# A change to a kernel

A Trainium2 kernel in raw Bass. Each change is traced through the code before it is run; then its result is given, and at the end why.

## The inputs

From the reference program:

~~~python
kernel_name = 'mk_adaln_attn_ffn_d1_seqx_r4_2db937'
~~~

The reference program's inputs, by name, type and shape:

~~~text
x: float32 [32, 64, 1024]
cond_128: float32 [32, 128]
fside_S_0: float32 [64]
L0_cond_W0: float32 [128, 128]
L0_cond_b0: float32 [128]
L0_cond_W1: float32 [128, 128]
L0_cond_b1: float32 [128]
L0_cond_W2: float32 [128, 8]
L0_cond_b2: float32 [8]
L0_cond_weight: float32 [8, 64, 64, 1]
L0_cond_bias_k: float32 [8, 64]
L0_attn_w_attn: float32 [3072, 1024]
L0_attn_w_proj: float32 [1024, 1024]
L0_attn_adapter_wte: float32 [10, 1024]
L0_attn_gating: float32 [1]
L0_cond2_weight: float32 [64, 16, 9]
L0_cond2_c_weight: float32 [64, 128]
L0_ffn_W_base: float32 [1024, 1024]
L0_ffn_b_base: float32 [1024]
L0_ffn_W_router: float32 [8, 1024]
L0_ffn_A: float32 [8, 16, 1024]
L0_ffn_B: float32 [8, 1024, 16]
~~~

## The kernel

This version passes the check below. Parts that the changes do not touch are left out, as marked.

~~~python
from contextlib import ExitStack
import numpy as np
import concourse.bass as bass
from concourse import mybir
F32 = mybir.dt.float32
F32R = mybir.dt.float32r
U32 = mybir.dt.uint32
ALU = mybir.AluOpType
ACT = mybir.ActivationFunctionType
AX = mybir.AxisListType.X
ds = bass.ds
P = 128
NB, NC, L = 32, 64, 1024
TOK = NB * NC
HD = 32
GH = P // HD
NG = L // P
UT = 512
NU = TOK // UT
UB = UT // NC
UP = UB // 2
KC = L // P
NP = NB // 2
NA = 10
# ... lines 25 to 28 left out
KW = 2 * NC + 2 * NA
PH = 8
CONV = NC // CG
NF = L + NE * RANK + NE
# ... lines 33 to 36 left out
Q_, K_, V_ = 0, 1, 2
# ... lines 38 to 40 left out
def wait(eng, sem, value):
    if not isinstance(value, int) or value > 0:
        eng.wait_ge(sem, value)
def split_passes(hi_l, lo_l, hi_r, lo_r):
    return ((hi_l, hi_r), (hi_l, lo_r), (lo_l, hi_r))
class Space:
    def __init__(self, nc, prefix, at):
        self.nc, self.prefix, self.at = nc, prefix, at
# ... lines 49 to 55 left out
def mixing(nc, ctx, d, psum, z, z_f, z_raw, ctx_dram, aggb_dram, first_weights, places):
    wst, whi, wlo, whi_f, w_first, w_hi, w_lo = first_weights
    tiny_at, small_at, aggT_at, x_at, aggb_at = places
    bank = [psum[:, 512 * i:512 * (i + 1)] for i in range(8)]
    small_bank, turned_bank, agg_psum = bank[7], bank[3], bank[5:7]
    def sem(name):
        return ctx.enter_context(nc.semaphore(name))
    sb = Space(nc, "m", tiny_at).take
    mlp = sb("mlp", [P, sum(MLP_COLS)])
    condT, w0, b0, w1, b1, w2, cwT = split_columns(mlp, MLP_COLS)
# ... lines 66 to 72 stand in the diff
    attT = sb("attT", [NM, NB])
    biask = sb("biask", [NM, NC])
    aggb_rows = sb("aggb_rows", [NB, NC])
    sb = Space(nc, "m", small_at).take
    mix = sb("mix", [P, sum(MIX_COLS)])
    mixw, pick = split_columns(mix, MIX_COLS)
    h0 = sb("h0", [P, NB])
# ... lines 80 to 85 stand in the diff
    aggb = [Space(nc, "m", at).take(f"aggb{u}", [P, UT]) for u, at in enumerate(aggb_at)]
    mlp_in = sem("m_mlp_in")
    consts = sem("m_consts")
    ones_set = sem("m_ones_set")
    ctx_mm = sem("m_ctx_mm")
    ctx_set = sem("m_ctx_set")
    ctx_out = sem("m_ctx_out")
    cleared = sem("m_cleared")
# ... lines 94 to 97 left out
    att_turned = sem("m_att_turned")
    att_spread = sem("m_att_spread")
    attT_copied = sem("m_attT_copied")
# ... lines 101 to 106 stand in the diff
    x_in = [sem(f"m_x_in{j}") for j in range(NX)]
    z_mm = sem("m_z_mm")
    z_sum = sem("m_z_sum")
    z_hi = sem("m_z_hi")
    z_lo = sem("m_z_lo")
    NCONST = 5
    HALVES = ((0, UP), (UP, NP))
    def slot_bank(i, half):
        return bank[(0, 1, 2, 4)[2 * (i % 2) + half]]
# ... lines 116 to 122 left out
    class Sync:
        def load_x(sp, i):
            if i >= NX:
                sp.wait_ge(z_mm, i - NX + 1)
            sp.dma_start(xbuf[i % NX][:], d["x"][2 * i:2 * i + 2].rearrange("b c l -> (b c) l")).then_inc(x_in[i % NX], 16)
        def load_w(sp, x):
            sp.dma_start(wst[:, :, x, :], d["wqkvT"][0][:, :, x, :]).then_inc(w_first[x], 16)
        def begin(sp):
# ... lines 131 to 134 left out
            sp.dma_start(ident[:], d["ident"][0:NB, 0:NB]).then_inc(consts, 16)
            sp.dma_start(biask[:], d["biask"]).then_inc(consts, 16)
            Sync.load_x(sp, 0)
            Sync.load_w(sp, K_)
            Sync.load_x(sp, 1)
            sp.wait_ge(ctx_set, 1)
# ... lines 141 to 153 stand in the diff
            pe.matmul(small_bank[:, 0:NB], w0, condT, start=True, stop=True).then_inc(mlp_mm, 1)
            pe.matmul(turned_bank[0:NB, 2 * NB:2 * NB + NC], condT, cwT, start=True, stop=True).then_inc(ctx_mm, 1)
            pe.wait_ge(mlp_act, 1)
            pe.matmul(small_bank[:, 64:64 + NB], w1, h0[:], start=True, stop=True).then_inc(mlp_mm, 1)
# ... lines 158 to 160 left out
            pe.matmul(small_bank[0:NB, 128:128 + NM], h1[:], w2, start=True, stop=False)
            pe.matmul(small_bank[0:NB, 128:128 + NM], ones[0:1, 0:NB], b2[:], start=False, stop=True).then_inc(mlp_mm, 1)
            pe.wait_ge(soft, 5)
            pe.matmul(turned_bank[:, 0:NB], att_wide[:].rearrange("b o k -> b (o k)"), ident[:], start=True, stop=True
                      ).then_inc(att_turned, 1)
            pe.wait_ge(attT_copied, 1)
            pe.matmul(small_bank[0:NB, 256:256 + NC], attT[:], biask[:], start=True, stop=True).then_inc(aggb_mm, 1)
            pe.wait_ge(att_spread, 1)
            for n in range(OB):
                for b in range(2):
                    mm = pe.matmul(agg_psum[n // 2][NC * b:NC * (b + 1), 256 * (n % 2):256 * (n % 2 + 1)],
                                   mixw[:, n * NC:(n + 1) * NC], att_sel[:, b, :, :].rearrange("p o i -> p (o i)"),
# ... lines 173 to 178 stand in the diff
            pe.wait_ge(x_in[i % NX], 16 * (i // NX + 1))
            wait(pe, z_sum, i - 1)
            for c in range(KC):
                mm = pe.matmul(slot_bank(i, c // 4)[:, (c % 4) * P:(c % 4 + 1) * P], xbuf[i % NX][:, c * P:(c + 1) * P],
                               aggT[:, i, :, :].rearrange("p b o -> p (b o)"), start=True, stop=True)
            mm.then_inc(z_mm, 1)
    class Scalar:
        def begin(act):
            for n, (h, b) in enumerate(((h0, b0), (h1, b1))):
                act.wait_ge(mlp_mm, n + 1)
                act.activation(h[:], small_bank[:, 64 * n:64 * n + NB], ACT.Gelu, bias=b[:, 0:1]).then_inc(mlp_act, 1)
            act.wait_ge(soft, 2)
            act.activation(att[:], att[:], ACT.Exp).then_inc(soft_exp, 1)
# ... lines 192 to 197 stand in the diff
            act.wait_ge(cleared, 1)
# ... lines 199 to 204 stand in the diff
        def high(act, i):
            act.wait_ge(z_sum, i + 1)
            act.activation(z_place(z, i, 0), raw_place(i), ACT.Copy).then_inc(z_hi, 1)
    class Vector:
        def begin(dve):
            dve.memset(ones[:], 1.0).then_inc(ones_set, 1)
            dve.wait_ge(consts, 16 * NCONST)
            dve.wait_ge(ctx_mm, 1)
            dve.tensor_tensor(ctx_bias[:], turned_bank[0:NB, 2 * NB:2 * NB + NC], fside[:], ALU.add).then_inc(ctx_set, 1)
            dve.wait_ge(mlp_mm, 3)
            dve.reduce_max(stat[:, 0:1], small_bank[0:NB, 128:128 + NM], AX).then_inc(soft, 1)
            dve.wait_ge(soft, 1)
            dve.tensor_scalar(att[:], small_bank[0:NB, 128:128 + NM], stat[:, 0:1], None, ALU.subtract).then_inc(soft, 1)
# ... lines 218 to 222 left out
            dve.tensor_scalar(att_wide[:], att[:].rearrange("b (a k) -> b a k", a=1).broadcast_to([NB, P // NM, NM]),
                              stat[:, 2:3], None, ALU.mult).then_inc(soft, 1)
            dve.wait_ge(att_turned, 1)
            dve.wait_ge(attT_copied, 1)
            dve.tensor_tensor(
                att_sel[:],
# ... lines 229 to 234 stand in the diff
            for i0, i1 in HALVES:
                for b in range(2):
                    agg_copy(dve.tensor_copy, 1, b, i0, i1).then_inc(agg_copied[1], 1)
        def weight_lo(dve, x):
            dve.wait_ge(w_hi[x], 1)
            dve.tensor_tensor(wlo[:, :, x, :], wst[:, :, x, :], whi_f[:, :, x, :], ALU.subtract).then_inc(w_lo[x], 1)
        def add(dve, i):
            dve.wait_ge(z_mm, i + 1)
            dve.wait_ge(aggb_in[i // UP], 16)
            bias = aggb[i // UP][:, i % UP * P:(i % UP + 1) * P].rearrange("p (a t) -> p a t", a=1)
            if i % 2 == 0:
                dve.tensor_tensor(raw_place(i), psum[:, 0:1024].rearrange("p (c t) -> p c t", t=P),
                                  bias.broadcast_to([P, KC, P]), ALU.add).then_inc(z_sum, 1)
            else:
                for half in range(2):
                    add = dve.tensor_tensor(raw_place(i)[:, 4 * half:4 * half + 4, :],
                                            slot_bank(i, half).rearrange("p (c t) -> p c t", t=P),
                                            bias.broadcast_to([P, 4, P]), ALU.add)
                add.then_inc(z_sum, 1)
        def low(dve, i):
            dve.wait_ge(z_hi, i + 1)
            dve.tensor_tensor(z_place(z, i, 1), raw_place(i), z_place(z_f, i, 0), ALU.subtract).then_inc(z_lo, 1)
    def clear(pool):
        pool.memset(aggT[:], 0.0).then_inc(cleared, 1)
    return (Sync, clear, Tensor, Scalar, Vector), ctx_out, z_mm, z_sum, z_lo
def program(nc, d, psum, z, zbase, y_dram, x1_dram, ctx_dram, aggb_dram, weights, out):
    wst, whi, wlo, whi_f, w_first, w_in, w_hi, w_lo = weights
    bank = [psum[:, 512 * i:512 * (i + 1)] for i in range(8)]
    with ExitStack() as ctx:
        def sem(name):
            return ctx.enter_context(nc.semaphore(name))
# ... lines 266 to 274 left out
        wfhi = [front.take(f"wfhi{i}", [P, NF], F32R) for i in range(KC - 1)]
        front.at = zbase + NU * Z
        wf_raw = [front.take(f"wf_raw{i}", [P, NF]) for i in range(KC)]
        wflo = [alias(f"wflo{i}", raw, [P, NF]) for i, raw in enumerate(wf_raw)]
        wfhi.append(front.take(f"wfhi{KC - 1}", [P, NF], F32R))
        yst = over.take("yst", [P, KC, P])
        yhi = over.take("yhi", [P, KC, P], F32R)
        ylo = over.take("ylo", [P, KC, P], F32R)
        xt = over.take("xt", [P, L])
        x1 = over.take("x1", [P, L])
        x1b = over.take("x1b", [P, L])
        osb = over.take("osb", [P, L])
# ... lines 287 to 292 stand in the diff
        wte2 = adapters.take("wte2", [P, KC * 2 * NA + P - 2 * NA], F32R)
        wte2_parts = wte2[:, 0:KC * 2 * NA].rearrange("p (c b a) -> p c b a", b=2, a=NA)
        adapters.at = max(adapters.at, front.at)
        both = Space(nc, "", adapters.at)
        ident = both.take("ident", [P, P])
        bbase = both.take("bbase", [P, L])
        toep = both.take("toep", [P, CONV, 2, P])
        iota = both.take("iota", [P, NE])
        x8 = both.take("x8", [P, 2 * CONV, L // PH + 1])
        attn = Space(nc, "a", both.at)
        sb = attn.take
        kbd = sb("kbd", [P, UB, KW])
        kbd_pad = sb("kbd_pad", [P, UB * (2 * 2 * NC - KW)])
        qr = sb("qr", [P, UT])
# ... lines 307 to 314 left out
        vbd = sb("vbd", [P, UP, 2, 2, 2 * HD])
        prob = [sb(f"prob{t}", [P, 8, NC]) for t in range(2)]
        pT = [sb(f"pT{t}", [P, UP, P]) for t in range(2)]
# ... lines 318 to 331 left out
        NCTX = 2
        ctxb = [sb(f"ctxb{i}", [P, P]) for i in range(NCTX)]
        pairs = Space(nc, "f", both.at)
# ... lines 335 to 340 stand in the diff
        hwTlo = sb("hwTlo", [P, P], F32R)
        lg = sb("lg", [P, NE])
        top = sb("top", [P, 8])
# ... lines 344 to 346 left out
        loraB = sb("loraB", [P, L])
        loraBhi = sb("loraBhi", [P, L], F32R)
        loraBlo = sb("loraBlo", [P, L], F32R)
        assert attn.at <= nc.sbuf_usable_end and pairs.at <= nc.sbuf_usable_end
        bS, bY, bQ, bK, bV = bank[0:4], bank[4], bank[5], bank[6], bank[7]
        bAT, bPT, bAD = bS[0], bS[1:3], bS[3]
        SW = 2 * P
# ... lines 354 to 356 left out
        bF, bC, bP, bT = psum[:, 0:3 * 512], psum[:, 3 * 512:5 * 512], psum[:, 5 * 512:7 * 512], psum[:, 7 * 512:8 * 512]
        CW = 388
        cuts = [(512 * i, CW * i, min(CW * (i + 1), NF)) for i in range(3)]
        HID = 512 * 2 + L - 2 * CW
        consts = sem("a_consts")
        cleared = sem("a_cleared")
        wte_hi = sem("a_wte_hi")
        wte_lo = sem("a_wte_lo")
        mm_done = {Q_: sem("a_q_mm"), K_: sem("a_k_mm"), V_: sem("a_v_mm")}
        turned = {Q_: sem("a_q_turned"), K_: sem("a_k_turned")}
        rotated = {Q_: sem("a_q_rotated"), K_: sem("a_k_rotated")}
# ... lines 368 to 371 left out
        vbd_set = sem("a_vbd_set")
# ... lines 373 to 383 left out
        ashifted = sem("a_ashifted")
# ... lines 385 to 401 left out
        y_copied = sem("a_y_copied")
        y_out = sem("a_y_out")
        NCONST, NCLEAR, NFCONST = 10, 4, 3
# ... lines 405 to 412 left out
        ctxb_in = [sem(f"f_ctxb_in{i}") for i in range(NCTX)]
        y_in = sem("f_y_in")
        y_hi = sem("f_y_hi")
# ... lines 416 to 421 stand in the diff
        loraB_in = sem("f_loraB_in")
        x8_in = sem("f_x8_in")
        conv_mm = sem("f_conv_mm")
        conv_set = sem("f_conv_set")
        c_hi = sem("f_c_hi")
        c_lo = sem("f_c_lo")
        ffn_mm = sem("f_ffn_mm")
# ... lines 429 to 434 left out
        lora_lo = sem("f_lora_lo")
        hwT_hi = sem("f_hwT_hi")
        hwT_set = sem("f_hwT_set")
# ... lines 438 to 443 stand in the diff
            return t.manual_sbuf_range[0]
        parts, ctx_out, z_mm, z_sum, z_lo = mixing(
# ... lines 446 to 452 stand in the diff
        def first(g, u):
            return isinstance(g, int) and g == 0 and u == 0
        def last(g):
            return isinstance(g, int) and g == NG - 1
        def refill(g, u):
            return u == NU - 1 and not last(g)
# ... lines 459 to 472 stand in the diff
                sp.dma_start(dst[:], d[src]).then_inc(fconsts, 16)
            def store_y(g, u):
                sp.wait_ge(y_copied, NU * g + u + 1)
# ... lines 476 to 479 left out
            def load_ctx(p):
                if p >= NCTX:
                    sp.wait_ge(conv_set, 2 * (p - NCTX + 1))
                sp.dma_start(ctxb[p % NCTX][:], ctx_dram[:, ds(p * P, P)].broadcast_to([P, P])).then_inc(ctxb_in[p % NCTX], 16)
# ... lines 484 to 486 left out
            def load_x(p):
                wait(sp, x1_set, p)
                sp.dma_start(xt[:], d["x"][ds(p * 2, 2)].rearrange("b c l -> (b c) l")).then_inc(x_in, 16)
            def early(u):
                if u == 1:
                    sp.wait_ge(mm_done[V_], NU * (NG - 1) + 1)
                    for c in range(KC):
                        sp.dma_start(wp_raw[:, c, :], d["wprojT"][c]).then_inc(wp_in, 16)
                if u == NU - 1:
                    sp.wait_ge(mm_done[V_], NU * NG - 1)
                    sp.wait_ge(y_out, 16 * (NU * (NG - 1) + 1))
# ... lines 498 to 515 left out
            def put_aside(p):
                sp.wait_ge(x1_set, p + 1)
                sp.dma_start(x1_dram[ds(p, 1)].rearrange("a t l -> (a t) l"), x1[:]).then_inc(x1_out, 16)
            def spread(p):
                sp.wait_ge(x1_out, 16 * (p + 1))
                wait(sp, conv_mm, 2 * p)
                for f in range(PH):
                    q, u = (f - TAPS // 2) % PH, int(f < TAPS // 2)
# ... lines 524 to 529 stand in the diff
            for n in range(NG * NU):
                unit_step(n // NU, n % NU)
            for i in range(2, KC - 1):
                sp.wait_ge(mm_done[V_], NU * NG)
# ... lines 534 to 536 left out
            load_x(1)
            spread(0)
            sp.wait_ge(proj_mm, 2)
            load_wf(KC - 1)
            store_y(NG - 1, NU - 1)
# ... lines 542 to 544 left out
            def pair_step(p, ahead):
                if ahead >= 2:
# ... lines 547 to 553 stand in the diff
                    put_aside(p + 2)
                    spread(p + 2)
# ... lines 556 to 570 stand in the diff
                pool.tensor_tensor(x1b[:].rearrange("p (m q) -> p q m", q=PH), x1[:].rearrange("p (q m) -> p q m", q=PH),
                                   bbase[:].rearrange("p (m q) -> p q m", q=PH), ALU.add).then_inc(x1b_set, 1)
            def pair_step(p, ahead):
                if ahead >= 1:
                    add_bias(p + 1)
            pool.wait_ge(aprobs, 2 * NG * NU)
            add_bias(0)
            for p in range(NP):
                pair_step(p, min(3, NP - 1 - p))
        @block.tensor
        def _(pe):
            mix_tensor.begin(pe)
            def attend_scores(m, groups):
                pe.wait_ge(rotated[Q_], m + 1)
# ... lines 585 to 587 left out
                wait(pe, ashifted, m)
                pe.wait_ge(akbd_set, groups)
                pe.wait_ge(avs_set, groups)
                for s in range(UP):
                    for b in range(2):
                        for t in range(2):
                            heads = slice(2 * HD * t, 2 * HD * (t + 1))
                            at = (s % 2) * SW
                            mm = pe.matmul(bS[2 * t + s // 2][NC * b:NC * b + NC, at:at + KW],
                                           qr[heads, (2 * s + b) * NC:(2 * s + b + 1) * NC],
                                           kbd[heads, 2 * s + b, :], start=True, stop=True)
                            if s == UP - 1 and b == 1:
                                mm.then_inc(scores, 1)
# ... lines 601 to 613 left out
            def attend_values(m, groups):
                y = y_bank(m)
                pe.wait_ge(aT_copied, m + 1)
                pe.wait_ge(avbd_set, groups)
                wait(pe, y_copied, m)
                pe.matmul(y[:], avbd[:], aT[:], start=True, stop=True)
                pe.wait_ge(vbd_set, m + 1)
                pe.wait_ge(pT_copied, 2 * m + 2)
                for s in range(UP):
                    for b in range(2):
                        for hp in range(2):
                            mm = pe.matmul(y[2 * HD * hp:2 * HD * (hp + 1), (2 * s + b) * NC:(2 * s + b + 1) * NC],
                                           vbd[:, s, b, hp, :], pT[hp][:, s, NC * b:NC * b + NC],
                                           start=False, stop=True, skip_group_check=True)
                mm.then_inc(y_mm, 1)
# ... lines 629 to 632 left out
            def project_chunk(x, dst, g, u, c):
# ... lines 634 to 637 left out
                for i, (w, zs) in enumerate(split_passes(whi, wlo, z[:, u, 0, c, :], z[:, u, 1, c, :])):
                    mm = pe.matmul(dst, w[:, c, x, :], zs,
# ... lines 640 to 650 left out
            def project_adapter(g, n):
                pe.wait_ge(wte_lo, 1)
                pe.wait_ge(w_lo[V_], g + 1)
                wait(pe, ashifted, n)
                for c in range(KC):
                    for i, w in enumerate((whi, wlo)):
                        mm = pe.matmul(bAD[:, 0:2 * P], wte2[:, c * 2 * NA:c * 2 * NA + P],
                                       w[:, c, K_:V_ + 1, :].rearrange("p x c -> p (x c)"),
                                       start=(c == 0 and i == 0), stop=(c == KC - 1 and i == 1))
                mm.then_inc(akv_mm, 1)
            def unit_step(g, u):
# ... lines 662 to 671 left out
                wait(pe, turned[Q_], n)
                project_qkv(Q_, bQ, g, u)
# ... lines 674 to 677 left out
                wait(pe, vbd_set, n)
                project_qkv(V_, bV, g, u)
                if att:
                    attend_values(n - 1, groups)
# ... lines 682 to 694 stand in the diff
            def convolve(p):
                pe.wait_ge(x8_in, 16 * PH * (p + 1))
                wait(pe, conv_set, 2 * p)
                for b in range(2):
                    for g in range(CONV):
                        for j in range(2):
                            o = 512 * b + P * g
                            mm = pe.matmul(bC[:, o:o + P], x8[:, CONV * b + g, j:j + P], toep[:, g, j, :],
                                           start=(j == 0), stop=(j == 1))
                    mm.then_inc(conv_mm, 1)
            def last_layer(p, columns, c):
                if isinstance(p, int) and p == 0:
# ... lines 707 to 713 stand in the diff
                        at, n0, n1 = cuts[k]
                        mm = pe.matmul(bF[:, at:at + n1 - n0], a[:, c, :], w[c][:, n0:n1],
                                       start=(c == 0 and i == 0), stop=(c == KC - 1 and i == 2))
                        if c == KC - 1 and i == 2 and k == 2:
                            mm.then_inc(hidden_mm, 1)
                        if c == KC - 1 and i == 2 and k == 1:
                            mm.then_inc(ffn_mm, 1)
            def turn_hidden(p):
# ... lines 722 to 738 stand in the diff
                for i in range(AHEAD):
                    mix_tensor.mix(pe, i)
                pe.wait_ge(z_lo, UP)
                i = AHEAD
                for x, dst in ((K_, bK), (Q_, bQ), (V_, bV)):
                    for c in range(KC):
                        project_chunk(x, dst, 0, 0, c)
                        if c % 2 and i < NP:
                            mix_tensor.mix(pe, i)
                            i += 1
                    if x == Q_:
                        project_adapter(0, 0)
            first_step()
            for n in range(1, NG * NU):
                unit_step(n // NU, n % NU)
            m = NG * NU - 1
            pe.wait_ge(turned[Q_], NG * NU)
            pe.wait_ge(turned[K_], NG * NU)
# ... lines 757 to 792 stand in the diff
        def _(act):
            mix_scalar.begin(act)
            for i in range(UP):
# ... lines 796 to 802 stand in the diff
            mix_scalar.weight_hi(act, V_)
            for i in range(UP + 3, NP - 5):
                mix_scalar.high(act, i)
            def split_hi(x, g, n):
                act.wait_ge(w_in, 16 * g)
                wait(act, mm_done[x], n)
                if x != Q_:
                    wait(act, akv_mm, g)
                act.activation(whi[:, :, x, :], wst[:, :, x, :], ACT.Copy).then_inc(w_hi[x], 1)
            def attend_exp(m):
                for t in range(2):
                    act.wait_ge(shifted, 2 * m + t + 1)
                    act.activation(prob[t][:], prob[t][:], ACT.Exp, scale=SCALE).then_inc(exped, 1)
                act.wait_ge(ashifted, m + 1)
                act.activation(atmp[:], atmp[:], ACT.Exp, scale=ASCALE).then_inc(aexped, 1)
            def attend_copies(m):
                act.wait_ge(a_tr, m + 1)
                wait(act, y_mm, m)
                act.activation(aT[:], bAT[:], ACT.Copy).then_inc(aT_copied, 1)
                for t, src in enumerate(bPT):
                    act.wait_ge(p_tr, 2 * m + t + 1)
                    act.activation(pT[t][:].rearrange("p s q -> p (s q)"), src[:], ACT.Copy).then_inc(pT_copied, 1)
            def y_copy(m):
                act.wait_ge(y_mm, m + 1)
                wait(act, y_out, 16 * m)
                act.activation(ysb[:], y_bank(m)[:], ACT.Copy).then_inc(y_copied, 1)
            def wproj_hi(c0, c1):
                for c in range(c0, c1):
                    act.wait_ge(mm_done[V_], NU * (NG - 1) + 2)
                    act.wait_ge(wp_in, 16 * KC)
                    act.activation(wphi[:, c, :], wp_raw[:, c, :], ACT.Copy).then_inc(wp_hi, 1)
            def wffn_hi(i0, i1):
                for i in range(i0, i1):
                    act.wait_ge(mm_done[V_], NU * NG)
                    act.wait_ge(wf_in[i], 16)
                    act.activation(wfhi[i][:], wf_raw[i][:], ACT.Copy).then_inc(wf_hi_set, 1)
            def split_y(p):
                act.wait_ge(y_in, 16 * (p + 1))
                wait(act, proj_mm, y_free(p))
                if p == 1:
# ... lines 843 to 852 stand in the diff
                act.activation(rs[:, 1:2], rs[:, 0:1], ACT.Exp).then_inc(route_exp, 1)
                act.wait_ge(hw_tr, p + 1)
                wait(act, lora_mm, 2 * p)
                act.activation(hwThi[:], bT[:, 0:P], ACT.Copy).then_inc(hwT_hi, 1)
            def unit_step(g, u):
# ... lines 858 to 868 left out
                for h in range(GH):
                    cp = act.activation(kbd[HD * h:HD * (h + 1), :, h % 2 * NC:(h % 2 + 1) * NC],
                                        kr[HD * h:HD * (h + 1), :].rearrange("p (b k) -> p b k", k=NC), ACT.Copy)
# ... lines 872 to 874 left out
                if n == 0:
                    for i in range(NP - 5, NP - 2):
                        mix_scalar.high(act, i)
                if u == 0:
                    act.wait_ge(akv_mm, g + 1)
# ... lines 880 to 887 stand in the diff
                    split_hi(Q_, g + 1, n + 1)
                if u == 0:
                    act.wait_ge(ak_tr, g + 1)
                    wait(act, scores, 2 * n)
                    for h in range(GH):
                        at = 2 * NC + h % 2 * NA
                        cp = act.activation(kbd[HD * h:HD * (h + 1), :, at:at + NA],
# ... lines 895 to 900 stand in the diff
                if refill(g, u):
                    split_hi(V_, g + 1, n + 1)
                if att:
# ... lines 904 to 909 stand in the diff
                            vbd[NC * h:NC * (h + 1), :, b, :, HD * h:HD * (h + 1)],
                            bV[NC * b:NC * (b + 1), :].rearrange("p (s a h e) -> p s a h e", s=UP, a=2, h=2)[:, :, :, h, :],
                            ACT.Copy)
                cp.then_inc(vbd_set, 1)
            for n in range(NG * NU):
                unit_step(n // NU, n % NU)
            m = NG * NU - 1
# ... lines 917 to 926 left out
            act.activation(loraBhi[:], loraB[:], ACT.Copy).then_inc(lora_hi, 1)
# ... lines 928 to 936 left out
        def _(dve):
# ... lines 938 to 973 left out
            def attend_softmax(m):
# ... lines 975 to 1007 left out
                dve.tensor_scalar(astat[:, 2, :], astat[:, 2, :], gate[:, 0:1], None, ALU.mult).then_inc(agated, 1)
                dve.wait_ge(agated, m + 1)
                wait(dve, a_tr, m)
                dve.tensor_tensor(atmp[:], atmp[:], aspread(2), ALU.mult).then_inc(aweighted, 1)
# ... lines 1012 to 1016 left out
                dve.tensor_tensor(parts[:, 1], flat, parts[:, 0].bitcast(F32), ALU.subtract).then_inc(aprobs, 1)
# ... lines 1018 to 1023 left out
            def wffn_lo(i):
                dve.wait_ge(wf_hi_set, i + 1)
                dve.tensor_tensor(wflo[i][:], wf_raw[i][:], wfhi[i][:].bitcast(F32), ALU.subtract).then_inc(wf_lo, 1)
            def split_y(p):
                dve.wait_ge(y_hi, p + 1)
                wait(dve, proj_mm, y_free(p))
                if p == 1:
                    dve.wait_ge(mm_done[V_], NU * NG)
                dve.tensor_tensor(y_hi_lo[p][1][:], yst[:], y_hi_lo[p][0][:].bitcast(F32), ALU.subtract).then_inc(y_lo, 1)
            def residual(p):
                dve.wait_ge(proj_mm, p + 1)
# ... lines 1035 to 1045 stand in the diff
                    dve.wait_ge(conv_mm, 2 * p + b + 1)
                    dve.tensor_tensor(
                        ct[:, :, tokens].rearrange("p q (g o) -> p g q o", g=CONV),
                        bC[:, 512 * b:512 * (b + 1)].rearrange("p (g q o) -> p g q o", g=CONV, q=PH),
# ... lines 1050 to 1057 stand in the diff
                def then(ins):
                    ins.then_inc(route, 1)
                    count[0] += 1
                    dve.wait_ge(route, base + count[0])
                dve.wait_ge(hidden_mm, p + 1)
                dve.tensor_copy(lg[:], bF[:, HID + P:HID + P + NE]).then_inc(route, 1)
                count[0] += 1
                then(dve.max(top[:], bF[:, HID + P:HID + P + NE]))
                dve.tensor_tensor(rs[:, 0:1], top[:, 1:2], top[:, 0:1], ALU.subtract).then_inc(route, 1)
# ... lines 1067 to 1081 left out
                dve.tensor_tensor(hw[:].rearrange("p (e r) -> p e r", r=RANK),
                                  bF[:, HID:HID + P].rearrange("p (e r) -> p e r", r=RANK),
                                  we[:, 2, :].rearrange("p (e a) -> p e a", a=1).broadcast_to([P, NE, RANK]),
                                  ALU.mult).then_inc(hw_set, 1)
                dve.wait_ge(hwT_hi, p + 1)
                wait(dve, lora_mm, 2 * p)
                dve.tensor_tensor(hwTlo[:], bT[:, 0:P], hwThi[:].bitcast(F32), ALU.subtract).then_inc(hwT_set, 1)
            def finish(p):
                dve.wait_ge(lora_mm, 2 * p + 1)
                dve.wait_ge(x1b_set, p + 1)
                wait(dve, stored, 16 * p)
                dve.tensor_tensor(osb[:, 2 * CW:L], bF[:, 1024:HID], x1b[:, 2 * CW:L], ALU.add).then_inc(hidden_free, 1)
                dve.wait_ge(lora_mm, 2 * p + 2)
# ... lines 1095 to 1100 stand in the diff
                    mix_on(UP + 1, UP + 2)
                    mix_vector.weight_lo(dve, Q_)
                    mix_on(UP + 2, UP + 4)
# ... lines 1104 to 1110 stand in the diff
                if n == 0:
                    mix_on(NP - 5, NP - 1)
# ... lines 1113 to 1120 stand in the diff
                    split_lo(K_, g + 1, n + 1)
                    split_lo(Q_, g + 1, n + 1)
                    split_lo(V_, g + 1, n + 1)
                if u == 0:
                    dve.wait_ge(akbd_set, g + 1)
                    wait(dve, avbd_set, g)
                    dve.tensor_tensor(avs[:], bAD[:, AVS:AVS + P], amask[:], ALU.mult).then_inc(avs_set, 1)
                    dve.wait_ge(avs_set, g + 1)
                    dve.tensor_scalar(avh[:], avs[:], alow[:, 0:1], None, ALU.mult).then_inc(avh_set, 1)
                    dve.wait_ge(avh_set, g + 1)
                    wait(dve, y_mm, n)
                    dve.tensor_tensor(avbd[:], avs[:], avh[:].bitcast(F32), ALU.subtract).then_inc(avbd_set, 1)
# ... lines 1133 to 1137 left out
            for n in range(NG * NU):
                unit_step(n // NU, n % NU)
            split_y(1)
            for i in range(3):
                wffn_lo(i)
            residual(0)
# ... lines 1144 to 1152 stand in the diff
            dve.tensor_tensor(loraBlo[:], loraB[:], loraBhi[:].bitcast(F32), ALU.subtract).then_inc(lora_lo, 1)
            def pair_step(p, ahead):
# ... lines 1155 to 1166 stand in the diff
                pair_step(p, min(3, NP - 1 - p))
ROUTE_EXP, ROUTE_ALL = 3, 12
def build(nc, d, out):
    y_dram = nc.dram_tensor("y_scratch", (NP, P, NG, P), F32).ap()
    ctx_dram = nc.dram_tensor("ctx_scratch", (1, TOK), F32).ap()
    aggb_dram = nc.dram_tensor("aggb_scratch", (1, TOK), F32).ap()
    x1_dram = nc.dram_tensor("x1_scratch", (NP, P, L), F32).ap()
    with ExitStack() as ctx:
        psum = ctx.enter_context(nc.psum_tensor("psum", [P, 8 * 512], F32))
# ... lines 1176 to 1181 left out
        w_first = {x: ctx.enter_context(nc.semaphore(f"w_first{x}")) for x in (Q_, K_, V_)}
        w_his = {x: ctx.enter_context(nc.semaphore(f"w_hi_set{x}")) for x in (Q_, K_, V_)}
        w_los = {x: ctx.enter_context(nc.semaphore(f"w_lo_set{x}")) for x in (Q_, K_, V_)}
# ... lines 1185 to 1247 left out
~~~

## The check

Each version is built for the chip and then run in the instruction-level simulator with its race detector on. The run must end, and the outputs must be finite and agree with the reference within bounds. A version can fail by a data race, a semaphore race, a deadlock, NaN or inf, wrong values, a read of memory that it has not written, or a refusal by the build. The simulator fills memory that was never written with NaN and refuses most reads of bytes that still belong to an earlier tile.

## Change 1, to the kernel above

~~~diff
--- before.py
+++ after.py
@@ -66,7 +66,7 @@
     fside = sb("fside", [NB, NC])
     ctx_bias = sb("ctx_bias", [NB, NC])
     b2 = sb("b2", [1, NM])
-    ones = sb("ones", [1, NB])
+    ones = sb("ones", [UB, P])
     ident = sb("ident", [NB, NB])
     att = sb("att", [NB, NM])
     stat = sb("stat", [NB, 4])
@@ -80,6 +80,7 @@
     h1 = sb("h1", [P, NB])
     att_wide = sb("att_wide", [NB, P // NM, NM])
     att_sel = sb("att_sel", [P, 2, P // NM, NP])
+    aggb_diag = sb("aggb_diag", [UB, UB, NC])
     aggT = Space(nc, "m", aggT_at).take("aggT", [P, NP, 2, NC])
     NX = len(x_at)
     xbuf = [Space(nc, "m", at).take(f"x{j}", [P, L]) for j, at in enumerate(x_at)]
@@ -101,6 +102,8 @@
     aggb_mm = sem("m_aggb_mm")
     aggb_copied = sem("m_aggb_copied")
     aggb_out = sem("m_aggb_out")
+    aggb_spread = sem("m_aggb_spread")
+    aggb_wide = sem("m_aggb_wide")
     aggb_in = [sem(f"m_aggb_in{u}") for u in range(NU)]
     agg_mm = sem("m_agg_mm")
     agg_copied = [sem(f"m_agg_copied{q}") for q in range(2)]
@@ -141,13 +144,12 @@
             sp.dma_start(ctx_dram.rearrange("a (b o) -> (a b) o", o=NC), ctx_bias[:]).then_inc(ctx_out, 16)
             sp.wait_ge(aggb_copied, 1)
             sp.dma_start(aggb_dram.rearrange("a (b o) -> (a b) o", o=NC), aggb_rows[:]).then_inc(aggb_out, 16)
-            Sync.load_x(sp, 2)
+            for i in range(2, NX):
+                Sync.load_x(sp, i)
             sp.wait_ge(aggb_out, 16)
-            for u in range(NU):
+            for u in range(1, NU):
                 sp.dma_start(aggb[u][:], aggb_dram[:, u * UT:(u + 1) * UT].broadcast_to([P, UT])).then_inc(aggb_in[u], 16)
-                if u == 0:
-                    Sync.load_w(sp, Q_)
-            Sync.load_w(sp, V_)
+            Sync.load_w(sp, Q_)
     class Tensor:
         def begin(pe):
             pe.wait_ge(mlp_in, 16)
@@ -173,6 +175,10 @@
                                    start=True, stop=True)
                 if n % 2:
                     mm.then_inc(agg_mm, 1)
+            pe.wait_ge(aggb_spread, 1)
+            pe.wait_ge(ctx_set, 1)
+            pe.matmul(turned_bank[:], ones[:], aggb_diag[:].rearrange("p b o -> p (b o)"), start=True, stop=True
+                      ).then_inc(aggb_wide, 1)
         def mix(pe, i):
             for q in range(2):
                 pe.wait_ge(agg_copied[q], 2 if i < UP else 4)
@@ -192,6 +198,7 @@
             act.wait_ge(att_turned, 1)
             act.activation(attT[:], turned_bank[0:NM, 0:NB], ACT.Copy).then_inc(attT_copied, 1)
             act.wait_ge(aggb_mm, 1)
+            act.wait_ge(aggb_spread, 1)
             act.activation(aggb_rows[:], small_bank[0:NB, 256:256 + NC], ACT.Copy).then_inc(aggb_copied, 1)
             Scalar.weight_hi(act, K_)
             act.wait_ge(agg_mm, 1)
@@ -199,6 +206,9 @@
             for i0, i1 in HALVES:
                 for b in range(2):
                     agg_copy(lambda o, i: act.activation(o, i, ACT.Copy), 0, b, i0, i1).then_inc(agg_copied[0], 1)
+                if i0 == 0:
+                    act.wait_ge(aggb_wide, 1)
+                    act.activation(aggb[0][:], turned_bank[:], ACT.Copy).then_inc(aggb_in[0], 16)
         def weight_hi(act, x):
             act.wait_ge(w_first[x], 16)
             act.activation(whi[:, :, x, :], wst[:, :, x, :], ACT.Copy).then_inc(w_hi[x], 1)
@@ -229,6 +239,11 @@
                 turned_bank[:, 0:NB].rearrange("p (i b a) -> p b a i", b=2, a=1).broadcast_to([P, 2, P // NM, NP]),
                 pick.rearrange("p (b o a) -> p b o a", b=1, a=1).broadcast_to([P, 2, P // NM, NP]), ALU.mult
                 ).then_inc(att_spread, 1)
+            dve.wait_ge(aggb_mm, 1)
+            dve.tensor_tensor(aggb_diag[:],
+                              small_bank[0:UB, 256:256 + NC].rearrange("p (a o) -> p a o", a=1).broadcast_to([UB, UB, NC]),
+                              ident[0:UB, 0:UB].rearrange("p (b a) -> p b a", a=1).broadcast_to([UB, UB, NC]), ALU.mult
+                              ).then_inc(aggb_spread, 1)
             Vector.weight_lo(dve, K_)
             dve.wait_ge(agg_mm, 2)
             dve.wait_ge(cleared, 1)
@@ -287,6 +302,7 @@
         ct = over.take("ct", [P, KC, P])
         assert over.at == zbase + 3 * Z
         y_hi_lo = [(yhi, ylo)] * NP
+        c_hi_lo = [None] * (NP - 1) + [(yhi, ylo)]
         y_hi_lo[1] = tuple(alias(f"y{part}_next", w[KC - 1], [P, KC, P]) for part, w in (("hi", wfhi), ("lo", wf_raw)))
         adapters_at = zbase + NU * Z + 3 * KC * 3 * P * 4
         adapters = Space(nc, "a", adapters_at)
@@ -335,6 +351,7 @@
         sb = pairs.take
         chi = sb("chi", [P, KC, P], F32R)
         clo = sb("clo", [P, KC, P], F32R)
+        c_hi_lo[0:NP - 1] = [(chi, clo)] * (NP - 1)
         assert pairs.at == both.at + UB * GH * NC * 4
         hw = sb("hw", [P, P])
         hwThi = sb("hwThi", [P, P], F32R)
@@ -416,6 +433,7 @@
         y_lo = sem("f_y_lo")
         x_in = sem("f_x_in")
         proj_mm = sem("f_proj_mm")
+        x1_half = sem("f_x1_half")
         x1_set = sem("f_x1_set")
         x1b_set = sem("f_x1b_set")
         x1_out = sem("f_x1_out")
@@ -438,6 +456,7 @@
         lora_mm = sem("f_lora_mm")
         hidden_free = sem("f_hidden_free")
         out_set = sem("f_out_set")
+        part_set = sem("f_part_set")
         stored = sem("f_stored")
         bank_free = (out_set, out_set, hidden_free)
         def place(t):
@@ -446,7 +465,7 @@
             nc, ctx, d, psum, z, z[:, :, :, :, :].bitcast(F32),
             [Space(nc, "f", zbase + u * Z + Z // 2).take(f"z_raw{u}", [P, KC, UT]) for u in range(NU)], ctx_dram, aggb_dram,
             (wst, whi, wlo, whi_f, w_first, w_hi, w_lo),
-            (place(kbd_pad), place(qr), place(bbase), [place(t) for t in (x8, prob[0], pT[0])],
+            (place(kbd_pad), place(qr), place(bbase), [place(t) for t in (x8, prob[0], pT[0], vbd)],
              [place(t) for t in (vT, aprob, aT, ysb)]))
         mix_sync, mix_clear, mix_tensor, mix_scalar, mix_vector = parts
         block = ctx.enter_context(nc.Block())
@@ -459,14 +478,18 @@
         def y_free(p):
             return {1: 0, 2: 1}.get(p, p)
         def y_bank(m):
-            return bY if m < NG * NU - 1 else bV
+            return bY if m < NG * NU - 1 else bK
+        def proj_banks(p):
+            return (bV, bQ) if p == 1 else (bQ, bK)
         @block.sync
         def _(sp):
             mix_sync.begin(sp)
+            mix_sync.load_x(sp, 4)
             for dst, src in ((wte, "wteT"), (cosT, "cos"), (sinT, "sin"), (mask, "mask"), (ident, "ident"),
                              (gate, "gate"), (asel, "asel"), (amask, "amask"), (afold, "afold"), (alow, "alow")):
                 sp.dma_start(dst[:], d[src]).then_inc(consts, 16)
-            for i in range(3, NP):
+            mix_sync.load_w(sp, V_)
+            for i in range(5, NP):
                 mix_sync.load_x(sp, i)
             sp.wait_ge(z_mm, NP)
             for dst, src in ((iota, "iota"), (bbase, "bbase"), (toep, "toep")):
@@ -524,6 +547,11 @@
                     sp.dma_start(x8[CG * f:CG * (f + 1), :, u:u + L // PH],
                                  x1_dram[ds(p, 1)].rearrange("a (g c) (q m) -> (a c) g q m", c=CG, q=PH)[:, :, q, :]
                                  ).then_inc(x8_in, 16)
+            def store_last():
+                for i, k in enumerate((2, 0, 1)):
+                    n0, n1 = cuts[k][1], min(cuts[k][2], L)
+                    sp.wait_ge(part_set, i + 1)
+                    sp.dma_start(out[NB - 2:NB].rearrange("b c l -> (b c) l")[:, n0:n1], osb[:, n0:n1]).then_inc(stored, 16)
             def store_out(p):
                 sp.wait_ge(out_set, p + 1)
                 sp.dma_start(out[ds(p * 2, 2)].rearrange("b c l -> (b c) l"), osb[:]).then_inc(stored, 16)
@@ -547,7 +575,10 @@
                     load_x(p + 2)
                 if ahead >= 3:
                     load_y(p + 3)
-                store_out(p)
+                if ahead >= 1:
+                    store_out(p)
+                else:
+                    store_last()
                 if p + NCTX < NP:
                     load_ctx(p + NCTX)
                 if ahead >= 2:
@@ -556,15 +587,16 @@
             for p in range(NP):
                 pair_step(p, min(3, NP - 1 - p))
             sp.wait_ge(y_out, 16 * NG * NU)
-            sp.wait_ge(stored, 16 * NP)
+            sp.wait_ge(stored, 16 * (NP + 2))
         @block.gpsimd
         def _(pool):
             mix_clear(pool)
             pool.memset(wte2[:].bitcast(F32), 0.0).then_inc(cleared, 1)
-            for t in (kbd, vbd):
-                pool.memset(t[:], 0.0).then_inc(cleared, 1)
+            pool.memset(kbd[:], 0.0).then_inc(cleared, 1)
             pool.wait_ge(z_sum, 2 * UP)
             pool.memset(aprob[:].bitcast(F32), 0.0).then_inc(cleared, 1)
+            pool.wait_ge(z_mm, NP)
+            pool.memset(vbd[:], 0.0).then_inc(cleared, 1)
             def add_bias(p):
                 pool.wait_ge(x1_set, p + 1)
                 wait(pool, out_set, p)
@@ -682,13 +714,16 @@
             def project_out(p, c0, c1):
                 if c0 == 0:
                     pe.wait_ge(y_lo, p + 1)
-                    wait(pe, x1_set, p)
+                    if p == 1:
+                        pe.wait_ge(x1_half, 1)
+                    else:
+                        wait(pe, x1_set, p)
                 for c in range(c0, c1):
                     if p == 0:
                         pe.wait_ge(wp_lo, c + 1)
                     for i, (y, w) in enumerate(split_passes(*y_hi_lo[p], wphi, wplo)):
                         for n in range(2):
-                            mm = pe.matmul(bP[:, n * 512:(n + 1) * 512], y[:, c, :], w[:, c, n * 512:(n + 1) * 512],
+                            mm = pe.matmul(proj_banks(p)[n], y[:, c, :], w[:, c, n * 512:(n + 1) * 512],
                                            start=(c == 0 and i == 0), stop=(c == KC - 1 and i == 2))
                 if c1 == KC:
                     mm.then_inc(proj_mm, 1)
@@ -707,7 +742,7 @@
                     pe.wait_ge(wf_lo, c + 1)
                 if c == 0:
                     pe.wait_ge(c_lo, 2 * (p + 1))
-                for i, (a, w) in enumerate(split_passes(chi, clo, wfhi, wflo)):
+                for i, (a, w) in enumerate(split_passes(*c_hi_lo[p], wfhi, wflo)):
                     for k in columns:
                         if c == 0 and i == 0:
                             wait(pe, bank_free[k], p)
@@ -722,17 +757,17 @@
                 pe.wait_ge(hw_set, p + 1)
                 wait(pe, hwT_set, p)
                 pe.transpose(bT[:, 0:P], hw[:], ident[:]).then_inc(hw_tr, 1)
-            def low_rank(p):
-                if isinstance(p, int) and p == 0:
+            def low_rank(p, columns=(2, 0, 1)):
+                if p == 0:
                     pe.wait_ge(lora_lo, 1)
                 pe.wait_ge(hwT_set, p + 1)
-                for k in (2, 0, 1):
+                for k in columns:
                     at, n0, n1 = cuts[k]
                     n1 = min(n1, L)
                     for h, w in split_passes(hwThi, hwTlo, loraBhi, loraBlo):
                         mm = pe.matmul(bF[:, at:at + n1 - n0], h[:], w[:, n0:n1],
                                        start=False, stop=True, skip_group_check=True)
-                    if k != 0:
+                    if k != 0 or p == NP - 1:
                         mm.then_inc(lora_mm, 1)
             def first_step():
                 AHEAD = UP + 2
@@ -757,36 +792,39 @@
             turn_values(m)
             project_out(0, 0, KC)
             attend_scores(m, NG)
-            project_out(1, 0, 6)
+            pe.wait_ge(vbd_set, NG * NU)
+            project_out(1, 0, KC)
             attend_transposes(m)
-            project_out(1, 6, KC)
-            attend_values(m, NG)
+            pe.wait_ge(ashifted, NG * NU)
+            pe.wait_ge(y_copied, NG * NU - 1)
             pe.wait_ge(fconsts, 16 * NFCONST)
             pe.wait_ge(edges, 2)
             convolve(0)
+            pe.wait_ge(x1_set, 1)
+            attend_values(m, NG)
+            pe.wait_ge(y_copied, NG * NU)
             project_out(2, 0, 2)
             def pair_step(p, ahead):
                 if ahead >= 2:
                     for c in range(KC):
                         last_layer(p, (2, 0, 1), c)
-                    c0, c1, c2 = (2, 5, 6) if p == 0 else (0, 3, 5)
+                    c0, c1 = (2, 5) if p == 0 else (0, 3)
                     project_out(p + 2, c0, c1)
-                    if p == 0:
-                        pe.wait_ge(y_copied, NG * NU)
                     turn_hidden(p)
-                    project_out(p + 2, c1, c2)
+                    convolve(p + 1)
                     low_rank(p)
-                    convolve(p + 1)
-                    project_out(p + 2, c2, KC)
+                    project_out(p + 2, c1, KC)
                     return
                 for k in (2, 0, 1):
                     if k == 1:
                         turn_hidden(p)
                     for c in range(KC):
                         last_layer(p, (k,), c)
-                if ahead == 1:
-                    convolve(p + 1)
-                low_rank(p)
+                        if ahead == 1 and k == 1 and c == 4:
+                            convolve(p + 1)
+                        if ahead == 0 and k == 1 and c == 3:
+                            low_rank(p, (2, 0))
+                low_rank(p, (1,) if ahead == 0 else (2, 0, 1))
             for p in range(NP):
                 pair_step(p, min(3, NP - 1 - p))
         @block.scalar
@@ -796,7 +834,7 @@
                 mix_scalar.high(act, i)
             mix_scalar.weight_hi(act, Q_)
             act.wait_ge(consts, 16 * NCONST)
-            act.wait_ge(cleared, NCLEAR - 1)
+            act.wait_ge(cleared, 2)
             act.activation(wte2_parts[:, :, 0, :], wte[:], ACT.Copy).then_inc(wte_hi, 1)
             for i in range(UP, UP + 3):
                 mix_scalar.high(act, i)
@@ -843,10 +881,13 @@
                     act.wait_ge(mm_done[V_], NU * NG)
                 act.activation(y_hi_lo[p][0][:], yst[:], ACT.Copy).then_inc(y_hi, 1)
             def split_conv(p):
-                wait(act, ffn_mm, p)
+                if p < NP - 1:
+                    wait(act, ffn_mm, p)
+                else:
+                    act.wait_ge(proj_mm, NP)
                 for b in range(2):
                     act.wait_ge(conv_set, 2 * p + b + 1)
-                    act.activation(chi[:, :, NC * b:NC * (b + 1)], ct[:, :, NC * b:NC * (b + 1)], ACT.Copy
+                    act.activation(c_hi_lo[p][0][:, :, NC * b:NC * (b + 1)], ct[:, :, NC * b:NC * (b + 1)], ACT.Copy
                                    ).then_inc(c_hi, 1)
             def route_and_copy(p):
                 act.wait_ge(route, ROUTE_EXP + ROUTE_ALL * p)
@@ -880,8 +921,7 @@
                     wait(act, ak_tr, g)
                     act.activation(akv[:], bAD[0:2 * NA, 0:2 * P], ACT.Copy).then_inc(akv_copied, 1)
                 if n == 0:
-                    for i in range(NP - 2, NP):
-                        mix_scalar.high(act, i)
+                    mix_scalar.high(act, NP - 2)
                 if att:
                     attend_copies(n - 1)
                 if refill(g, u):
@@ -895,6 +935,8 @@
                                             bAD[HD * h:HD * (h + 1), AKT:AKT + NA].rearrange("p (b a) -> p b a", b=1)
                                             .broadcast_to([HD, UB, NA]), ACT.Copy)
                     cp.then_inc(akbd_set, 1)
+                if n == 0:
+                    mix_scalar.high(act, NP - 1)
                 act.wait_ge(mm_done[V_], n + 1)
                 wait(act, v_tr, n)
                 act.activation(vT[:], bV[:], ACT.Copy).then_inc(vT_copied, 1)
@@ -904,6 +946,8 @@
                     y_copy(n - 1)
                 act.wait_ge(v_tr, n + 1)
                 wait(act, y_mm, n)
+                if n == 0:
+                    act.wait_ge(cleared, NCLEAR)
                 for b in range(2):
                     for h in range(2):
                         cp = act.activation(
@@ -1035,11 +1079,24 @@
                 dve.wait_ge(x_in, 16 * (p + 1))
                 wait(dve, x1b_set, p)
                 wait(dve, x1_out, 16 * p)
-                dve.tensor_tensor(x1[:].rearrange("p (q m) -> p m q", q=PH), bP.rearrange("p (m q) -> p m q", q=PH),
-                                  xt[:].rearrange("p (m q) -> p m q", q=PH), ALU.add).then_inc(x1_set, 1)
+                if p >= 2:
+                    dve.tensor_tensor(x1[:].rearrange("p (q m) -> p m q", q=PH), bP.rearrange("p (m q) -> p m q", q=PH),
+                                      xt[:].rearrange("p (m q) -> p m q", q=PH), ALU.add).then_inc(x1_set, 1)
+                    return
+                for n, src in enumerate(proj_banks(p)):
+                    half = slice(P // 2 * n, P // 2 * (n + 1))
+                    add = dve.tensor_tensor(x1[:].rearrange("p (q m) -> p m q", q=PH)[:, half, :],
+                                            src.rearrange("p (m q) -> p m q", q=PH),
+                                            xt[:].rearrange("p (m q) -> p m q", q=PH)[:, half, :], ALU.add)
+                    if p == 0 and n == 0:
+                        add.then_inc(x1_half, 1)
+                add.then_inc(x1_set, 1)
             def convolved(p):
                 wait(dve, c_lo, 2 * p)
-                wait(dve, ffn_mm, p)
+                if p < NP - 1:
+                    wait(dve, ffn_mm, p)
+                else:
+                    dve.wait_ge(proj_mm, NP)
                 dve.wait_ge(ctxb_in[p % NCTX], 16 * (p // NCTX + 1))
                 for b in range(2):
                     tokens = slice(NC * b, NC * (b + 1))
@@ -1050,8 +1107,8 @@
                         ctxb[p % NCTX][:, b * NC:(b + 1) * NC].rearrange("p (g a o) -> p g a o", g=CONV, a=1)
                         .broadcast_to([P, CONV, PH, CG]), ALU.add).then_inc(conv_set, 1)
                     dve.wait_ge(c_hi, 2 * p + b + 1)
-                    dve.tensor_tensor(clo[:, :, tokens], ct[:, :, tokens], chi[:, :, tokens].bitcast(F32), ALU.subtract
-                                      ).then_inc(c_lo, 1)
+                    dve.tensor_tensor(c_hi_lo[p][1][:, :, tokens], ct[:, :, tokens],
+                                      c_hi_lo[p][0][:, :, tokens].bitcast(F32), ALU.subtract).then_inc(c_lo, 1)
             def router(p):
                 base = ROUTE_ALL * p
                 count = [0]
@@ -1095,6 +1152,14 @@
                 dve.tensor_tensor(osb[:, 0:2 * CW].rearrange("p (a c) -> p a c", a=2),
                                   bF[:, 0:1024].rearrange("p (a c) -> p a c", a=2)[:, :, 0:CW],
                                   x1b[:, 0:2 * CW].rearrange("p (a c) -> p a c", a=2), ALU.add).then_inc(out_set, 1)
+            def finish_last():
+                dve.wait_ge(x1b_set, NP)
+                wait(dve, stored, 16 * (NP - 1))
+                for i, k in enumerate((2, 0, 1)):
+                    at, n0, n1 = cuts[k]
+                    n1 = min(n1, L)
+                    dve.wait_ge(lora_mm, 2 * (NP - 1) + i + 1)
+                    dve.tensor_tensor(osb[:, n0:n1], bF[:, at:at + n1 - n0], x1b[:, n0:n1], ALU.add).then_inc(part_set, 1)
             def unit_step(g, u):
                 n = NU * g + u
                 if n == 0:
@@ -1104,7 +1169,7 @@
                     mix_vector.weight_lo(dve, V_)
                     mix_on(UP + 4, NP - 5)
                 if n == 1:
-                    dve.wait_ge(cleared, NCLEAR)
+                    dve.wait_ge(cleared, NCLEAR - 1)
                 if not first(g, u):
                     attend_softmax(n - 1)
                 rotate(K_, bK, kr, n, ((kbd_set, n),), n)
@@ -1113,8 +1178,8 @@
                 rotate(Q_, bQ, qr, n, ((scores, 2 * n),), n)
                 if n == 0:
                     mix_on(NP - 1, NP)
+                if n == 1:
                     mix_vector.low(dve, NP - 1)
-                if n == 1:
                     dve.memset(x8[0:P // 2, :, 0:1], 0.0).then_inc(edges, 1)
                     dve.memset(x8[P // 2:P, :, L // PH:L // PH + 1], 0.0).then_inc(edges, 1)
                 if refill(g, u):
@@ -1144,9 +1209,10 @@
             attend_softmax(NG * NU - 1)
             split_y(2)
             residual(1)
+            wffn_lo(3)
             dve.wait_ge(fconsts, 16 * NFCONST)
             convolved(0)
-            for i in range(3, KC):
+            for i in range(4, KC):
                 wffn_lo(i)
             dve.wait_ge(y_out, 16 * NG * NU)
             dve.wait_ge(lora_hi, 1)
@@ -1155,12 +1221,11 @@
                 if ahead >= 2 and p > 0:
                     split_y(p + 2)
                 router(p)
-                if ahead >= 2:
-                    finish(p)
                 if ahead >= 1:
                     convolved(p + 1)
-                if ahead < 2:
                     finish(p)
+                else:
+                    finish_last()
                 if ahead >= 2:
                     residual(p + 2)
             for p in range(NP):
~~~

### Trace

1. The hunks in diff order.
- `ones` becomes [UB, P] = [8, 128].
- New SBUF `aggb_diag` [8, 8, 64]; new semaphores `aggb_spread`, `aggb_wide`.
- Sync: `load_x` for 2..NX-1; the `aggb[0]` DMA goes; `load_w(V_)` moves out.
- PE: a matmul into `turned_bank` (bank 3). ACT: copies it to `aggb[0]`, adding 16 to `aggb_in[0]`. DVE: writes `aggb_diag` from bank 7.
- `c_hi_lo`: pair 15 uses (`yhi`, `ylo`).
- `x1_half`, `part_set` added; a fourth x slot at `vbd`; `y_bank(15)` = bank 6; `proj_banks(1)` = banks 7, 5.
- `store_last`, final `stored` count; the `vbd` memset goes last.
- PE: tail order, `convolve` before `low_rank`, `low_rank` by columns.
- ACT: `cleared` waits, `high(15)` later.
- DVE: `residual` in halves, `finish_last`, `low(15)` later, `wffn_lo(3)` earlier, `convolved` before `finish`.

2. Does the tiny area fit `kbd_pad`? `kbd_pad` holds 8 × (256 - 148) = 864 floats. The 256-column slices of `agg_psum` give P // NM × NP = 256, so NM = 8. The `mlp` column constants are left out; from the uses it needs 32 + 128 + 1 + 128 + 1 + 8 + 64 = 362. The rest is 64 + 64 + 8 + 128 + 32 + 8 + 4 + 32 + 64 + 64 = 468. The sum of 830 floats, 3320 bytes against 3456, fits unless padding is hidden in the constants.

3. Can the new `aggb_diag`, placed from `qr` on, overwrite live data? It ends about 5952 bytes past `qr`; the tiles there are partly left out. Its last reader is the PE matmul that increments `aggb_wide`. ACT writes `aggb[0]` after that wait. The constant DMAs follow `load_x(4)`, which waits `z_mm` ≥ 1, and PE's first mix follows that matmul. `qr` and `kr` are written after DVE adds that waited `aggb_in[0]`. Later tenants are ordered.

4. Is the spread matmul right? `ones` [8, 128] transposed times a diagonal of 8 rows gives row b's 64 values at columns 64b..64b+63 on all partitions: tokens 0..511, as the DMA gave. It is one bank of 512 fp32. Bank 3's earlier readers are `ctx_set` (waited), `att_sel` (`att_spread`) and `attT` (`attT_copied`). DVE reads bank 7 after `aggb_mm`, and ACT reads it only after `aggb_spread`, so there is no bank conflict. DVE has one PSUM input and one SBUF input, which is legal. Bank 3's next writer, `project_adapter(0, 0)`, follows `pe.wait_ge(z_lo, UP)`, which follows adds that waited `aggb_in[0]`.

5. Is `.then_inc(aggb_in[0], 16)` on an activation allowed? The Trainium skill gives 16 for DMA and 1 for compute as semaphore rules. The value 16 exactly meets `dve.wait_ge(aggb_in[i // UP], 16)`, and no DMA increments that semaphore now (`range(1, NU)`). Whether the builder objects to the number is not decided by the printed code; a small risk remains.

6. Can this prologue deadlock? PE issues `aggb_mm` before waiting `att_spread`. DVE gives `att_spread`, then waits `aggb_mm`, then gives `aggb_spread`. ACT copies `attT` earlier and waits `aggb_spread` afterwards. ACT's `aggb_wide` wait is met by PE's begin, before any mix. No cycle.

7. Fourth x slot. `vbd` is 4·2·2·64 = 1024 floats, exactly [P, L]. `load_x(4)` waits `z_mm` 1 and reuses slot 0; `load_x(7)` waits 4 and reuses slot 3; `load_x(15)` waits 12. PE waits `16 * (i // 4 + 1)`. The memset now follows `pool.wait_ge(z_mm, NP)`, and ACT's first `vbd` write waits `cleared` 4. The order is wte2 1, kbd 2, aprob 3, vbd 4: ACT's wait of 2 covers wte2 and kbd, and DVE's 3 at n = 1 covers aprob.

8. Does moving `high(15)` and `low(15)` starve anything? `high(15)` waits `z_sum` 16, from `mix_on(NP - 1, NP)` after rotate Q of unit 0, which needs nothing ACT does later. `low(15)` falls in unit 1; only unit 3 needs z of pair 15. Unit 1's own Q projection uses pairs 4..7. It closes.

9. The tail banks. `project_out(0)` uses 5, 6. `project_out(1)` uses 7, 5 after `vbd_set` 16 (ACT finished with bank 7) and `x1_half` 1 (DVE finished with bank 5); the other half of residual(0) reads bank 6. `convolve(0)` writes 3, 4: the transposes and `ashifted` 16 follow the score reads, and `y_copied` 15 frees bank 4. `attend_values(15)` writes bank 6 after `x1_set` 1. `project_out(2)` writes 5, 6 after `y_copied` 16 and `x1_set` 2, which also frees bank 7 for `turn_hidden(0)`.

10. Does that tail hang? `convolve(0)` needs `spread(0)`, hence residual(0), which precedes DVE's `attend_softmax(15)`. `load_wf(7)` overwrites the pair-1 split only after `proj_mm` 2. The early `wffn_lo(3)` needs `wf_hi_set` 4; the ACT order around it is left out. If ACT ran `split_conv(0)` before `wffn_hi` 3 there would be a cycle, but no printed line shows that.

11. Halves in `residual`: bank 5 in pair 0 and bank 7 in pair 1 hold columns 0..511, that is m = 0..63 with q = 8; the slices `P // 2 * n` match. `x1_set` sits on the second add, in DVE order.

12. Steady pair p = 1: PE runs last_layer(1), project_out(3, 0, 3), turn_hidden(1), convolve(2), low_rank(1), project_out(3, 3, 8). DVE runs split_y(3), router(1), convolved(2), finish(1), residual(3). `convolve(2)` needs spread(2), which sync does at the end of pair 0 after residual(2). `convolved(2)` waits `ffn_mm` 2, already given. `finish(1)` waits `lora_mm` 3 and 4, and `residual(3)` waits `proj_mm` 4. The orders agree. For p = 0, spread(1) lies in left-out lines before the loop.

13. The last pairs. p = 14: `turn_hidden(14)`, five chunks of k = 1, `convolve(15)`, three chunks. `convolved(15)` waits `proj_mm` 16, not `ffn_mm` 15, which is right because its split goes to `yhi`, `ylo`, whose last reader is `project_out(15)` in pair 13. `last_layer(15)` and both writers use `c_hi_lo[15]`; both token halves are written before `c_lo` 32. p = 15: `low_rank(15, (2, 0))` follows `turn_hidden(15)` and accumulates in banks 2 and 0, while bank 1 is still being summed. PSUM bits are cleared per bank, so bank 1 is untouched.

14. Counts. `lora_mm` is 30 after pair 14 and reaches 31, 32, 33 in order 2, 0, 1; `finish_last` waits exactly those. Fifteen `store_out` plus three pieces give 18 × 16 = `16 * (NP + 2)`. `finish_last` waits `stored` 240 before rewriting `osb`; pieces 776..1023, 0..387 and 388..775 are disjoint. `out_set` 15 suffices for `add_bias(15)` and `bank_free` at p = 15.

15. Nothing printed fails. The riskiest new access is pair 15's split over `yhi`, `ylo`, closed by `act.wait_ge(proj_mm, NP)` and its DVE twin; the tail's bank 6 reuse is closed by `pe.wait_ge(x1_set, 1)`. Remaining doubt lies in the hidden ACT order and the increment of 16. The forecast is a pass.

Verdict before the run: it passes the check (chance of passing: 82 in 100).

### Result

The version passed the check. It also gave the right result on a Trainium2 chip.

## Why change 1 passed

A near version failed with a data race:

~~~text
PsumBankConflict: PSUM bank conflict (core 0): Activation READ(psum) and the earlier DVE READ(psum) both use PSUM bank 7, partitions 0-31, and nothing orders them: the earlier instruction is DVE instruction #9 and engine Activation is only synchronized with DVE instructions through #7.
Prior Instruction I-9731 : DVE TensorTensor wait:S[m_aggb_mm]>=1 out=[dt.float32@m_aggb_diag_157_set:[[512, 8], [1, 512]]] in=[dt.float32@psum_set+3840:[[4096, 8], [0, 8], [1, 64]], dt.float32@m_ident_146_set:[[32, 8], [1, 8], [0, 64]]] op=AluOpType.mult  update:S[m_aggb_spread]++1
[cut]
~~~

From that version to this one:

~~~diff
--- before.py
+++ after.py
@@ -199,4 +199,5 @@
             act.activation(attT[:], turned_bank[0:NM, 0:NB], ACT.Copy).then_inc(attT_copied, 1)
             act.wait_ge(aggb_mm, 1)
+            act.wait_ge(aggb_spread, 1)
             act.activation(aggb_rows[:], small_bank[0:NB, 256:256 + NC], ACT.Copy).then_inc(aggb_copied, 1)
             Scalar.weight_hi(act, K_)
~~~

The place most easily broken is PSUM bank 7, columns 256 to 319. After `aggb_mm`, two engines read overlapping bytes: DVE builds `aggb_diag` from `small_bank[0:UB, 256:256 + NC]`, and ACT copies `small_bank[0:NB, 256:256 + NC]` into `aggb_rows`. Both reads lie in partitions 0-31. Waiting on `aggb_mm` alone orders each after the matmul but not against the other.

The line that keeps it right is `act.wait_ge(aggb_spread, 1)`, placed before the ACT copy: DVE's tensor_tensor increments `aggb_spread` on completion, so ACT reads only afterwards.

The near version differs by that one line. Its message names the pair: an Activation read and DVE TensorTensor I-9731, which waits `m_aggb_mm`, writes `m_aggb_diag` and updates `m_aggb_spread`, both on "PSUM bank 7, partitions 0-31", with ACT synchronized with DVE only through #7.

The rule comes from the message and from the Trainium skill's PSUM page: two engines on one bank and quadrant collide, reads against reads included. The page reports this as a hardware error with wrong data when the two accesses happen at the same time, so the near version could harm a chip run if the two reads overlapped (not run there). The passing version also gave the right result on a chip.

The trace in hindsight. Step 4 decided it: "ACT reads it only after `aggb_spread`, so there is no bank conflict" names the exact access and line that the near version lacks. Step 15 nevertheless ranked other places as riskiest; the near run shows that bank 7 was a real one. The pass settles the doubts left open in step 5 (an activation incrementing by 16), step 2 (constants left out, 830 floats against 864) and step 10 (hidden ACT order around `wffn_hi`) for the build and the simulator. Steps 2, 3, 10 and 12 rested partly on left-out lines. Steps 1, 9 and 10 use a wrong unit count: NG is 8 and NU is 4, so `NG * NU` is 32. The last unit is therefore 31, which makes it `y_bank(31)`, `attend_values(31)` and `attend_softmax(31)`, and the waits are for 32 on `vbd_set` and `ashifted` and for 31 and then 32 on `y_copied`, not 15 and 16. The order argued there is written in terms of `NG * NU` in the code and is unchanged by this.

To carry over. When a change adds a second engine's read of a PSUM result, check that the two readers are ordered with each other and not only after the matmul, because reads by two engines of one bank and quadrant collide.
